# A change to a kernel

A Trainium2 kernel in Tile for eight cores. Each change is traced through the code before it is run; then its result is given, and at the end why.

## The inputs

From the reference program:

~~~python
kernel_name = 'mk_flamingo_gated_d2_seqx_r8_74ca0c'
~~~

The reference program's inputs, by name, type and shape, before any split over the cores:

~~~text
x: bfloat16 [128, 64, 128]
ctx_1024: bfloat16 [128, 64, 128]
g_xattn: bfloat16 [2]
g_ffn: bfloat16 [2]
L0_xattn_Wq: bfloat16 [128, 128]
L0_xattn_bq: bfloat16 [128]
L0_xattn_Wk: bfloat16 [128, 128]
L0_xattn_bk: bfloat16 [128]
L0_xattn_Wv: bfloat16 [128, 128]
L0_xattn_bv: bfloat16 [128]
L0_xattn_Wo: bfloat16 [128, 128]
L0_xattn_bo: bfloat16 [128]
L0_ffn_W1: bfloat16 [8, 128, 512]
L0_ffn_b1: bfloat16 [8, 512]
L0_ffn_W2: bfloat16 [8, 512, 128]
L0_ffn_b2: bfloat16 [8, 128]
L1_xattn_W_vk: bfloat16 [128, 128]
L1_xattn_b_vk: bfloat16 [128]
L1_xattn_W_lk: bfloat16 [128, 128]
L1_xattn_b_lk: bfloat16 [128]
L1_xattn_W_vv: bfloat16 [128, 128]
L1_xattn_b_vv: bfloat16 [128]
L1_xattn_W_lv: bfloat16 [128, 128]
L1_xattn_b_lv: bfloat16 [128]
L1_ffn_gate_w: bfloat16 [8, 128]
L1_ffn_gate_bias: bfloat16 [8]
L1_ffn_w1: bfloat16 [8, 128, 128]
L1_ffn_w3: bfloat16 [8, 128, 128]
L1_ffn_w2: bfloat16 [8, 128, 128]
L1_ffn_sw1: bfloat16 [256, 128]
L1_ffn_sw3: bfloat16 [256, 128]
L1_ffn_sw2: bfloat16 [128, 256]
~~~

## The kernel

This version passes the check below.

~~~python
import concourse.tile as tile
from concourse import bass, mybir
from concourse.libnrt import PhysicalAddress, logical_to_physical_core_id
from concourse.kernels.custom_comms.operand import get_peer_info
from concourse.masks import make_identity
BF = mybir.dt.bfloat16
F32 = mybir.dt.float32
I32 = mybir.dt.int32
ACT = mybir.ActivationFunctionType
ALU = mybir.AluOpType
AX = mybir.AxisListType
NG = 4
T = 2
NE = 8
def input_shard_spec():
    s = (("core_a", "core_b", "hbm"), None, None)
    return {"x": s, "ctx_1024": s}
def kernel(tc, ins, outs):
    nc = tc.nc
    out = outs[0][:, :, :]
    ins = {k: v[(slice(None),) * len(v.shape)] for k, v in ins.items()}
    with (
        nc.allow_low_precision("bf16 operands, fp32 accumulation"),
        tc.sbuf_pool(name="const", bufs=1) as cp,
        tc.sbuf_pool(name="work", bufs=2) as wp,
        tc.sbuf_pool(name="res", bufs=1) as rp,
        tc.psum_pool(name="ps", bufs=2) as pp,
        tc.tile_pool(name="scr", bufs=1, space=bass.MemoryType.DRAM) as dp,
    ):
        xg, cg = [], []
        xr = ins["x"].flatten_outer_dims().rearrange("(g t p) c -> g p t c", g=NG, p=128)
        cr = ins["ctx_1024"].flatten_outer_dims().rearrange("(g t p) c -> g p t c", g=NG, p=128)
        for g in range(NG):
            xt = rp.tile([128, T, 128], BF, name=f"x{g}")
            ct = rp.tile([128, T, 128], BF, name=f"c{g}")
            xg.append(xt)
            cg.append(ct)
        def load_group(g):
            nc.sync.dma_start(out=xg[g][:], in_=xr[g])
            nc.sync.dma_start(out=cg[g][:], in_=cr[g])
        def wtile(shape, name, dt=BF):
            return cp.tile(shape, dt, name=name)
        nat = wtile([128, 8, 128], "nat")
        names = ["L0_xattn_Wq", "L0_xattn_Wk", "L0_xattn_Wv", "L0_xattn_Wo",
                 "L1_xattn_W_vk", "L1_xattn_W_lk", "L1_xattn_W_vv", "L1_xattn_W_lv"]
        load_group(0)
        for i, n in enumerate(names[:4]):
            nc.scalar.dma_start(out=nat[:, i, :], in_=ins[n])
        brow = wtile([128, 3, 128], "brow")
        nc.vector.memzero(brow[:])
        bvraw = wtile([1, 128], "bvraw")
        nc.sync.dma_start(out=brow[0:1, 0, :], in_=ins["L0_xattn_bq"].unsqueeze(0))
        nc.sync.dma_start(out=brow[0:1, 1, :], in_=ins["L0_xattn_bk"].unsqueeze(0))
        nc.sync.dma_start(out=bvraw[:], in_=ins["L0_xattn_bv"].unsqueeze(0))
        brow2 = wtile([128, 3, 128], "brow2")
        nc.vector.memzero(brow2[:])
        for i, n in enumerate(["L0_xattn_bo", "L1_xattn_b_vv", "L1_xattn_b_lv"]):
            nc.sync.dma_start(out=brow2[0:1, i, :], in_=ins[n].unsqueeze(0))
        gts = wtile([128, 4], "gts")
        nc.sync.dma_start(out=gts[:, 0:2], in_=ins["g_xattn"].partition_broadcast(128))
        nc.sync.dma_start(out=gts[:, 2:4], in_=ins["g_ffn"].partition_broadcast(128))
        load_group(1)
        W1 = wtile([128, NE, 512], "W1")
        W1r = wtile([128, NE, 512], "W1r")
        W2 = wtile([128, NE, 4, 128], "W2")
        b2p = wtile([128, T, 128], "b2p")
        nc.vector.memzero(b2p[:])
        nc.gpsimd.dma_start(out=W1[:], in_=ins["L0_ffn_W1"].rearrange("e c f -> c e f"))
        nc.gpsimd.dma_start(out=W1r[:], in_=ins["L0_ffn_W1"][:, 0, :].partition_broadcast(128))
        nc.gpsimd.dma_start(out=W2[:], in_=ins["L0_ffn_W2"].rearrange("e (k p) o -> p e k o", p=128))
        for t in range(T):
            nc.sync.dma_start(out=b2p[t:2 * NE:2, t, :], in_=ins["L0_ffn_b2"])
        load_group(2)
        load_group(3)
        for i, n in enumerate(names[4:]):
            nc.sync.dma_start(out=nat[:, 4 + i, :], in_=ins[n])
        bcol = wtile([128, 2], "bcol")
        nc.sync.dma_start(out=bcol[:, 0:1], in_=ins["L1_xattn_b_lk"].unsqueeze(1))
        nc.sync.dma_start(out=bcol[:, 1:2], in_=ins["L1_xattn_b_vk"].unsqueeze(1))
        gwn = wtile([128, 128], "gwn")
        nc.vector.memzero(gwn[:])
        nc.sync.dma_start(out=gwn[0:8, :], in_=ins["L1_ffn_gate_w"])
        gbias = wtile([128, NE], "gbias")
        nc.sync.dma_start(out=gbias[:], in_=ins["L1_ffn_gate_bias"].partition_broadcast(128))
        NX = NE + 2
        w1n = wtile([128, NX, 128], "w1n")
        w3n = wtile([128, NX, 128], "w3n")
        w2n = wtile([128, NX, 128], "w2n")
        nc.sync.dma_start(out=w1n[:, 0:NE, :], in_=ins["L1_ffn_w1"].rearrange("e i d -> i e d"))
        nc.sync.dma_start(out=w3n[:, 0:NE, :], in_=ins["L1_ffn_w3"].rearrange("e i d -> i e d"))
        nc.sync.dma_start(out=w2n[:, 0:NE, :], in_=ins["L1_ffn_w2"].rearrange("e d i -> d e i"))
        nc.sync.dma_start(out=w1n[:, NE:, :], in_=ins["L1_ffn_sw1"].rearrange("(s i) d -> i s d", i=128))
        nc.sync.dma_start(out=w3n[:, NE:, :], in_=ins["L1_ffn_sw3"].rearrange("(s i) d -> i s d", i=128))
        nc.sync.dma_start(out=w2n[:, NE:, :], in_=ins["L1_ffn_sw2"].rearrange("d (s i) -> d s i", i=128))
        ident = wtile([128, 128], "ident")
        make_identity(nc, ident[:])
        E0 = wtile([128, 128], "E0")
        nc.vector.memzero(E0[:])
        nc.vector.memset(E0[0:1, :], 1.0)
        BIG = 1.0e30
        ind = wtile([128, 128], "ind")
        nc.vector.memzero(ind[:])
        nc.vector.memset(ind[0:1, 0:64], 1.0)
        nc.vector.memset(ind[32:33, 64:128], 1.0)
        neg = wtile([128, 128], "neg")
        nc.vector.memzero(neg[:])
        nc.vector.memset(neg[0:1, 64:128], -BIG)
        nc.vector.memset(neg[32:33, 0:64], -BIG)
        iota9 = wtile([128, T, 9], "iota9", F32)
        for j in range(9):
            nc.gpsimd.memset(iota9[:, :, j:j + 1], float((j + 7) % 8))
        mhalf = wtile([128, T], "mhalf", F32)
        nc.gpsimd.memset(mhalf[:], -0.5)
        Mpad, Gpad = [], []
        for g in range(NG):
            Mt = wtile([128, 128], f"Mpad{g}")
            Gt = wtile([128, 128], f"Gpad{g}")
            nc.gpsimd.memset(Mt[:], 0.0)
            nc.gpsimd.memset(Gt[:], 0.0)
            Mpad.append(Mt)
            Gpad.append(Gt)
        land = wtile([128, 8, 2 * NG, 128], "land")
        nc.gpsimd.memset(land[:].bitcast(F32), 0.0)
        tg = wtile([128, 4], "tg", F32)
        nc.scalar.activation(tg[:], gts[:], ACT.Tanh)
        nc.vector.tensor_scalar(tg[:, 2:3], tg[:, 2:3], 0.5, None, op0=ALU.mult)
        def mm(o, lhsT, rhs, start=True, stop=True):
            return nc.tensor.matmul(o, lhsT=lhsT, rhs=rhs, start=start, stop=stop, skip_group_check=True)
        def psum(tag, shape=None, dt=F32, bufs=None):
            return pp.tile(shape, dt, name=tag, tag=tag, bufs=bufs)
        def transpose_w(dst_ap, src_aps, evac):
            n = len(src_aps)
            pt = psum("mm", [128, 4, 128], BF)
            for i, s in enumerate(src_aps):
                nc.tensor.transpose(pt[:, i, :], s, ident[:])
            evac(dst_ap, pt[:, 0:n, :])
        def acopy(o, i):
            nc.scalar.activation(o, i, ACT.Copy)
        def vcopy(o, i):
            nc.vector.tensor_copy(o, i)
        wqkvT = wtile([128, 3, 128], "wqkvT")
        woT = wtile([128, 128], "woT")
        pt = psum("mm", [128, 4, 128], BF)
        for i in range(4):
            nc.tensor.transpose(pt[:, i, :], nat[:, i, :], ident[:])
        nc.vector.tensor_copy(wqkvT[:, 0:2, :], pt[:, 0:2, :])
        nc.vector.tensor_copy(wqkvT[:, 2, :].rearrange("p (d e) -> p e d", d=8),
                              pt[:, 2, :].rearrange("p (e d) -> p e d", d=8))
        nc.vector.tensor_copy(woT[:], pt[:, 3, :])
        nc.vector.tensor_copy(brow[0:1, 2, :].rearrange("p (d e) -> p e d", d=8),
                              bvraw[:].rearrange("p (e d) -> p e d", d=8))
        def layernorm(xin, xn_out, tag):
            st = wp.tile([128, T, 6], F32, name=f"st{tag}")
            mv = wp.tile([128, T, 2], F32, name=f"mv{tag}")
            for t in range(T):
                nc.vector.bn_stats(st[:, t, :], xin[:, t, :])
            for t in range(T):
                nc.vector.bn_aggr(mv[:, t, :], st[:, t, :])
            rs = wp.tile([128, T], F32, name=f"rs{tag}")
            nc.gpsimd.tensor_scalar(rs[:], mv[:, :, 1], 1e-5, None, op0=ALU.add)
            nc.gpsimd.tensor_tensor(rs[:], rs[:], mhalf[:], op=ALU.pow)
            for t in range(T):
                nc.vector.tensor_scalar(xn_out[:, t, :], xin[:, t, :], mv[:, t, 0:1], rs[:, t:t + 1],
                                        op0=ALU.subtract, op1=ALU.mult)
            return mv, rs
        def transpose2(src, name, evac=None, bufs=None):
            pt = psum("mm", [128, T, 128], BF)
            for t in range(T):
                nc.tensor.transpose(pt[:, t, :], src[:, t, :], ident[:])
            o = wp.tile([128, T, 128], BF, name=name, bufs=bufs)
            (evac or acopy)(o[:], pt[:])
            return o
        x1s, x2s, x3s, ctxTs = {}, {}, {}, {}
        def stage_attn0(g):
            x = xg[g]
            xn = wp.tile([128, T, 128], BF, name="xn1")
            layernorm(x, xn, "a")
            xnT = transpose2(xn, "xnT1")
            ctxT = rp.tile([128, T, 128], BF, name=f"ctxT{g}")
            pt = psum("mm", [128, T, 128], BF)
            for t in range(T):
                nc.tensor.transpose(pt[:, t, :], cg[g][:, t, :], ident[:])
            acopy(ctxT[:], pt[:])
            ctxTs[g] = ctxT
            qkv = wp.tile([128, T, 384], BF, name="qkv")
            for t in range(T):
                pq = psum("mm", [128, 384])
                mm(pq[:], E0[:], brow[:].rearrange("p a b -> p (a b)"), True, False)
                mm(pq[:, 0:128], xnT[:, t, :], wqkvT[:, 0, :], False, False)
                mm(pq[:, 128:384], ctxT[:, t, :], wqkvT[:, 1:3, :].rearrange("p a b -> p (a b)"), False, True)
                acopy(qkv[:, t, :], pq[:])
            P1 = wp.tile([128, T, 256, 8], BF, name="P1")
            for t in range(T):
                q = qkv[:, t, 0:128].rearrange("p (h d) -> p h d", d=8).unsqueeze(2).to_broadcast([128, 16, 16, 8])
                k = qkv[:, t, 128:256].rearrange("p (e d) -> p e d", d=8).unsqueeze(1).to_broadcast([128, 16, 16, 8])
                nc.vector.tensor_tensor(P1[:, t].rearrange("p (h e) d -> p h e d", e=16), q, k, op=ALU.mult)
            S = psum("att", [128, T * 256])
            for d in range(8):
                mm(S[:], ident[:], P1[:, :, :, d], d == 0, d == 7)
            nmx = wp.tile([128, T * 16], BF, name="nmx")
            nc.vector.tensor_reduce(nmx[:], S[:].rearrange("p (h e) -> p h e", e=16), axis=AX.X, op=ALU.max, negate=True)
            mm(S[:].rearrange("p (h e) -> p h e", e=16), ident[:],
               nmx[:].unsqueeze(2).to_broadcast([128, T * 16, 16]), False, True)
            P2 = wp.tile([128, T * 16, 9, 16], BF, name="P2")
            nc.scalar.activation(P2[:, :, 8, :], S[:].rearrange("p (h e) -> p h e", e=16), ACT.Exp,
                                 scale=float(8.0 ** -0.5))
            for t in range(T):
                a = P2[:, t * 16:(t + 1) * 16, 8, :].unsqueeze(2).to_broadcast([128, 16, 8, 16])
                v = qkv[:, t, 256:384].rearrange("p (d e) -> p d e", e=16).unsqueeze(1).to_broadcast([128, 16, 8, 16])
                nc.vector.tensor_tensor(P2[:, t * 16:(t + 1) * 16, 0:8, :], a, v, op=ALU.mult)
            AV = psum("att", [128, T * 16, 9])
            for e in range(16):
                mm(AV[:], ident[:], P2[:, :, :, e], e == 0, e == 15)
            ri = wp.tile([128, T * 16], F32, name="ri")
            nc.vector.reciprocal(ri[:], AV[:, :, 8])
            cx = wp.tile([128, T, 128], BF, name="cx")
            nc.vector.tensor_tensor(cx[:].rearrange("p t (h d) -> p (t h) d", d=8), AV[:, :, 0:8],
                                    ri[:].unsqueeze(2).to_broadcast([128, T * 16, 8]), op=ALU.mult)
            cxT = transpose2(cx, "cxT")
            po = psum("mm", [128, T, 128])
            mm(po[:], E0[:], brow2[:, 0, :].unsqueeze(1).to_broadcast([128, T, 128]), True, False)
            for t in range(T):
                mm(po[:, t, :], cxT[:, t, :], woT[:], False, t == T - 1)
            x1 = rp.tile([128, T, 128], F32, name=f"x1_{g}")
            nc.vector.scalar_tensor_tensor(x1[:], po[:], tg[:, 0:1], x[:], op0=ALU.mult, op1=ALU.add)
            x1s[g] = x1
        def bcast_rows(src_pad, name, g):
            pt = psum("mm", [128, 128], BF)
            nc.tensor.transpose(pt[:], src_pad[:], ident[:])
            MT = wp.tile([128, 128], BF, name=f"{name}T")
            acopy(MT[:], pt[:])
            scr = dp.tile([16, 128], BF, name=f"{name}scr{g}")
            nc.sync.dma_start(out=scr[:], in_=MT[0:16, :])
            B = wp.tile([128, NE, T, 128], BF, name=f"{name}B")
            nc.sync.dma_start(out=B[:].rearrange("p e t k -> p (e t k)"), in_=scr[:].rearrange("s k -> (s k)").partition_broadcast(128))
            return MT, B
        def setup_ffn0():
            nc.vector.tensor_tensor(W1[:], W1[:], W1r[:], op=ALU.subtract)
            nc.sync.dma_start(out=W1[0:1, :, :], in_=ins["L0_ffn_b1"].unsqueeze(0))
        def stage_ffn0(g):
            x1 = x1s[g]
            xn = wp.tile([128, T, 128], BF, name="xn2")
            mv, rs = layernorm(x1, xn, "b")
            V = nc.vector
            s = wp.tile([128, T], F32, name="hs")
            V.tensor_tensor(s[:], x1[:, :, 0], x1[:, :, 1], op=ALU.add)
            V.scalar_tensor_tensor(s[:], mv[:, :, 0], -2.0, s[:], op0=ALU.mult, op1=ALU.add)
            V.tensor_tensor(s[:], s[:], rs[:], op=ALU.mult)
            a = wp.tile([128, T], F32, name="ha")
            V.scalar_tensor_tensor(a[:], s[:], -1.0, s[:], op0=ALU.mult, op1=ALU.max)
            r = wp.tile([128, T], F32, name="hr")
            V.tensor_scalar(r[:], a[:], 8388608.0, None, op0=ALU.add)
            V.tensor_scalar(r[:], r[:], 8388608.0, None, op0=ALU.subtract)
            V.tensor_tensor(a[:], r[:], a[:], op=ALU.is_gt)
            V.tensor_tensor(r[:], r[:], a[:], op=ALU.subtract)
            V.tensor_scalar(s[:], s[:], 0.0, 2.0, op0=ALU.is_ge, op1=ALU.mult)
            V.scalar_tensor_tensor(s[:], s[:], -1.0, r[:], op0=ALU.add, op1=ALU.mult)
            mi = wp.tile([128, T], I32, name="hm")
            V.tensor_scalar(mi[:], s[:], 16.0, None, op0=ALU.add)
            V.tensor_scalar(mi[:], mi[:], 7, None, op0=ALU.bitwise_and)
            E9 = wp.tile([128, T, 9], F32, name="E9")
            V.tensor_tensor(E9[:], iota9[:], mi[:].unsqueeze(2).to_broadcast([128, T, 9]), op=ALU.is_equal)
            V.tensor_tensor(Mpad[g][:, 0:16].rearrange("p (e t) -> p t e", t=T), E9[:, :, 0:8], E9[:, :, 1:9], op=ALU.add)
            nc.gpsimd.memset(xn[:, :, 0:1], 1.0)
            xnT = transpose2(xn, "xnT2")
            MT, MB = bcast_rows(Mpad[g], "M", g)
            xe = wp.tile([128, NE, T, 128], BF, name="xe")
            V.tensor_tensor(xe[:], xnT[:].unsqueeze(1).to_broadcast([128, NE, T, 128]), MB[:], op=ALU.mult)
            acc = psum("acc", [128, T, 128], bufs=1)
            for t in range(T):
                mm(acc[:, t, :], MT[:], b2p[:, t, :], t == 0, False)
            n = 0
            for e in range(NE):
                for c2 in range(2):
                    z = psum("z", [128, 2, T, 128], bufs=3)
                    for c in range(2):
                        mm(z[:, c], W1[:, e, (c2 * 2 + c) * 128:(c2 * 2 + c + 1) * 128], xe[:, e])
                    h = wp.tile([128, 2, T, 128], BF, name="h", bufs=4)
                    if n % 3 == 2:
                        V.tensor_scalar(h[:], z[:], 0.0, None, op0=ALU.max)
                    else:
                        nc.scalar.activation(h[:], z[:], ACT.Relu)
                    n += 1
                    for c in range(2):
                        for t in range(T):
                            mm(acc[:, t, :], h[:, c, t, :], W2[:, e, c2 * 2 + c, :], False,
                               e == NE - 1 and c2 == 1 and c == 1 and t == T - 1)
            x2 = rp.tile([128, T, 128], F32, name=f"x2_{g}")
            V.scalar_tensor_tensor(x2[:], acc[:], tg[:, 2:3], x1[:], op0=ALU.mult, op1=ALU.add)
            x2s[g] = x2
        Mf = wtile([128, 128], "Mf")
        ub = wtile([128, 128], "ub")
        wb = wtile([128, 1], "wb", F32)
        wvvT = wtile([128, 2, 128], "wvvT")
        def setup_x1():
            sc = float(128.0 ** -0.5)
            pf = psum("mm", [128, 130])
            mm(pf[:, 0:128], nat[:, 5, :], nat[:, 4, :])
            mm(pf[:, 128:129], nat[:, 4, :], bcol[:, 0:1])
            mm(pf[:, 129:130], nat[:, 5, :], bcol[:, 1:2])
            nc.vector.tensor_scalar(Mf[:], pf[:, 0:128], sc, None, op0=ALU.mult)
            nc.vector.tensor_scalar(wb[:], pf[:, 128:129], sc, None, op0=ALU.mult)
            nc.vector.tensor_scalar(ub[:], pf[:, 129:130].to_broadcast([128, 128]), sc, None, op0=ALU.mult)
            transpose_w(wvvT[:], [nat[:, 6, :], nat[:, 7, :]], vcopy)
        lastexp = []
        def stage_x1(g):
            x2 = x2s[g]
            ctxT = ctxTs[g]
            xn = wp.tile([128, T, 128], BF, name="xn3")
            layernorm(x2, xn, "c")
            xnT = transpose2(xn, "xnT3")
            pk = psum("mm", [128, T, 128])
            mm(pk[:], Mf[:], ctxT[:])
            kf = wp.tile([128, T, 128], BF, name="kf")
            nc.scalar.activation(kf[:], pk[:], ACT.Identity, bias=wb[:])
            S = psum("att", [128, T, 128])
            for t in range(T):
                mm(S[:, t, :], ind[:], neg[:], True, False)
                mm(S[:, t, :], ub[:], ctxT[:, t, :], False, False)
                mm(S[:, t, :], xnT[:, t, :], kf[:, t, :], False, True)
            pv = psum("mm", [128, T, 128])
            mm(pv[:], E0[:], brow2[:, 1, :].unsqueeze(1).to_broadcast([128, T, 128]), True, False)
            for t in range(T):
                mm(pv[:, t, :], xnT[:, t, :], wvvT[:, 0, :], False, t == T - 1)
            vv = wp.tile([128, T, 128], BF, name="vv")
            acopy(vv[:], pv[:])
            nm = wp.tile([128, T], F32, name="nm")
            nc.vector.tensor_reduce(nm[:], S[:], axis=AX.X, op=ALU.max, negate=True)
            ex = wp.tile([128, T, 128], BF, name="ex")
            sm = wp.tile([128, T], F32, name="sm")
            for t in range(T):
                nc.scalar.activation(ex[:, t, :], S[:, t, :], ACT.Exp, bias=nm[:, t:t + 1], accum_out=sm[:, t:t + 1])
            nc.vector.reciprocal(sm[:], sm[:])
            at = wp.tile([128, T, 128], BF, name="at")
            for t in range(T):
                nc.vector.tensor_scalar(at[:, t, :], ex[:, t, :], sm[:, t:t + 1], None, op0=ALU.mult)
            pn = psum("mm", [128, T, 128])
            mm(pn[:], E0[:], brow2[:, 2, :].unsqueeze(1).to_broadcast([128, T, 128]), True, False)
            for t in range(T):
                mm(pn[:, t, :], ctxT[:, t, :], wvvT[:, 1, :], False, False)
            for t in range(T):
                mm(pn[:, t, :], at[:, t, :], vv[:, t, :], False, t == T - 1)
            vp = wp.tile([128, T, 128], BF, name="vp")
            acopy(vp[:], pn[:])
            atT = transpose2(at, "atT")
            po = psum("att", [128, T, 128])
            for t in range(T):
                mm(po[:, t, :], atT[:, t, :], vp[:, t, :])
            x3 = rp.tile([128, T, 128], F32, name=f"x3_{g}")
            nc.vector.scalar_tensor_tensor(x3[:], po[:], tg[:, 1:2], x2[:], op0=ALU.mult, op1=ALU.add)
            x3s[g] = x3
        gwT = wtile([128, 128], "gwT")
        w1T = wtile([128, NX, 128], "w1T")
        w3T = wtile([128, NX, 128], "w3T")
        w2T = wtile([128, NX, 128], "w2T")
        def setup_ffn1():
            transpose_w(gwT[:].unsqueeze(1), [gwn[:]], vcopy)
            i = 0
            for dst, src in ((w1T, w1n), (w3T, w3n), (w2T, w2n)):
                for a in range(0, NX, 4):
                    b = min(NX, a + 4)
                    transpose_w(dst[:, a:b, :], [src[:, j, :] for j in range(a, b)], acopy if i % 2 else vcopy)
                    i += 1
        xn4Ts, GBs = {}, {}
        def stage_router(g):
            x3 = x3s[g]
            V = nc.vector
            xn = wp.tile([128, T, 128], BF, name="xn4")
            layernorm(x3, xn, "d")
            xnT = transpose2(xn, "xnT4", bufs=NG)
            xn4Ts[g] = xnT
            pl = psum("mm", [128, T, NE])
            for t in range(T):
                mm(pl[:, t, :], xnT[:, t, :], gwT[:, 0:NE])
            mx = wp.tile([128, T], F32, name="gmx")
            V.tensor_reduce(mx[:], pl[:], axis=AX.X, op=ALU.max)
            lg = wp.tile([128, T, NE], F32, name="glg")
            V.tensor_tensor(lg[:], pl[:], mx[:].unsqueeze(2).to_broadcast([128, T, NE]), op=ALU.subtract)
            ei = nc.scalar.activation(lg[:], lg[:], ACT.Exp)
            lastexp.append(ei)
            sm = wp.tile([128, T], F32, name="gsm")
            V.tensor_reduce(sm[:], lg[:], axis=AX.X, op=ALU.add)
            V.reciprocal(sm[:], sm[:])
            V.tensor_tensor(lg[:], lg[:], sm[:].unsqueeze(2).to_broadcast([128, T, NE]), op=ALU.mult)
            sb = wp.tile([128, T, NE], F32, name="gsb")
            V.tensor_tensor(sb[:], lg[:], gbias[:].unsqueeze(1).to_broadcast([128, T, NE]), op=ALU.add)
            m8 = wp.tile([128, T, 8], F32, name="gm8")
            for t in range(T):
                V.max(m8[:, t, :], sb[:, t, :])
            V.tensor_tensor(sb[:], sb[:], m8[:, :, 1:2].to_broadcast([128, T, NE]), op=ALU.is_ge)
            V.tensor_tensor(Gpad[g][:, 0:16].rearrange("p (e t) -> p t e", t=T), sb[:], lg[:], op=ALU.mult)
            _, GB = bcast_rows(Gpad[g], "G", g)
            xgt = wp.tile([128, NE, T, 128], BF, name="xgt", bufs=NG)
            V.tensor_tensor(xgt[:], xnT[:].unsqueeze(1).to_broadcast([128, NE, T, 128]), GB[:], op=ALU.mult)
            GBs[g] = xgt
        def stage_ffn1(g):
            xnT, xgt, x3 = xn4Ts[g], GBs[g], x3s[g]
            acc = psum("acc", [128, T, 128], bufs=1)
            first = True
            order = list(range(NE, NX, 2)) + list(range(0, NE, 2))
            for e in order:
                h1 = psum("z", [128, 2, T, 128], bufs=3)
                h3 = psum("z", [128, 2, T, 128], bufs=3)
                for c in range(2):
                    mm(h1[:, c], w1T[:, e + c, :], xnT[:])
                for c in range(2):
                    mm(h3[:, c], w3T[:, e + c, :], xnT[:] if e >= NE else xgt[:, e + c])
                si = wp.tile([128, 2, T, 128], BF, name="si", bufs=3)
                ai = nc.scalar.activation(si[:], h1[:], ACT.Silu)
                tc.add_manual_dep(ai.ins, lastexp[-1].ins.name, mybir.DependencyInfo(
                    mybir.DependencyClass.NoSync, mybir.DependencyReason.DATA), reason="one table switch")
                hh = wp.tile([128, 2, T, 128], BF, name="hh", bufs=3)
                nc.vector.tensor_tensor(hh[:], h3[:], si[:], op=ALU.mult)
                for c in range(2):
                    for t in range(T):
                        mm(acc[:, t, :], hh[:, c, t, :], w2T[:, e + c, :], first,
                           e == order[-1] and c == 1 and t == T - 1)
                        first = False
            fo = rp.tile([128, T, 128], BF, name=f"fo{g}")
            nc.vector.scalar_tensor_tensor(fo[:], acc[:], tg[:, 3:4], x3[:], op0=ALU.mult, op1=ALU.add)
            return fo
        for g in range(NG):
            stage_attn0(g)
            if g == 0:
                setup_ffn0()
            stage_ffn0(g)
            if g == 0:
                setup_x1()
            stage_x1(g)
            if g == 0:
                setup_ffn1()
            stage_router(g)
        orr = out.flatten_outer_dims().rearrange("(r n p) c -> p r n c", r=8, p=128)
        with tc.collective(replica_groups=[list(range(8))], shared_outs=[land[:]], sems=NG) as cc:
            for g in range(NG):
                fo = stage_ffn1(g)
                nc.sync.dma_start(out=orr[:, 0, T * g:T * g + T, :], in_=fo[:])
                for arm in tc.SwitchCoreId([mybir.EngineType.Pool]):
                    r = arm.logical % 8
                    root = arm.logical - r
                    if r == 0:
                        if g == 0:
                            cc.wait_entry_barrier(synchronizes=[land[:]])
                        total = 0
                        for k in range(1, 8):
                            src = PhysicalAddress.from_phys(logical_to_physical_core_id(root + k, arm.node_id_4, trn_type="TRN2"))
                            total += bin(get_peer_info(src, arm.pa).peer_dma_mask).count("1")
                        cc.wait_inc(cc.sems[g], total, acquire=[land[:, :, T * g:T * g + T, :]])
                    else:
                        dst = PhysicalAddress.from_phys(logical_to_physical_core_id(root, arm.node_id_4, trn_type="TRN2"))
                        info = get_peer_info(arm.pa, dst)
                        cc.remote_dma(land[:, r, T * g:T * g + T, :], fo[:], remote_sem=cc.sems[g],
                                      pid=info.peer_pid, routing_id=info.peer_routing_id,
                                      dma_engine_mask=info.peer_dma_mask)
                for t in range(T):
                    eng = nc.sync if t else nc.scalar
                    eng.dma_start(out=orr[:, 1:8, T * g + t, :], in_=land[:, 1:8, T * g + t, :])
~~~

## The check

Each version is built for the chip and then run in the instruction-level simulator with its race detector on. The run must end, and the outputs must be finite and agree with the reference within bounds. A version can fail by a data race, a semaphore race, a deadlock, NaN or inf, wrong values, a read of memory that it has not written, or a refusal by the build. The simulator fills memory that was never written with NaN and refuses most reads of bytes that still belong to an earlier tile. Tile gives a tile its slot at its first write; tiles of one tag take their slots in the order in which the code first writes them, while other ready work may be reordered; a deadlock over slots is found when the kernel is built. The race detector takes semaphore waits and drains, with what follows from them, as order. Queue order serves between TensorE's matmuls and transposes, except in the row-tile case below; on another engine it does not order a compute instruction's write after an earlier compute instruction's read, whatever the distance. It also counts as data races, when nothing orders them, two engines on one PSUM bank and 32-partition quadrant, reads included; two matmuls from different row tiles of one tiling mode into one bank and quadrant; and two Pool instructions in which different Q7 cores both read or both write the same 16 partitions, the cores being counted from each operand's start partition. A wait on an engine's compute instruction covers its earlier compute instructions. Most reads of SBUF or PSUM bytes last written under another tensor's name are refused, padding included.

## Change 1, to the kernel above

~~~diff
--- before.py
+++ after.py
@@ -157,11 +157,13 @@
             for t in range(T):
                 nc.vector.bn_aggr(mv[:, t, :], st[:, t, :])
             rs = wp.tile([128, T], F32, name=f"rs{tag}")
-            nc.gpsimd.tensor_scalar(rs[:], mv[:, :, 1], 1e-5, None, op0=ALU.add)
-            nc.gpsimd.tensor_tensor(rs[:], rs[:], mhalf[:], op=ALU.pow)
-            for t in range(T):
-                nc.vector.tensor_scalar(xn_out[:, t, :], xin[:, t, :], mv[:, t, 0:1], rs[:, t:t + 1],
-                                        op0=ALU.subtract, op1=ALU.mult)
+            nc.gpsimd.tensor_scalar(rs[:], mv[:, :, 1], 1e-5, -0.5, op0=ALU.add, op1=ALU.pow)
+            yield 1.5
+            for t in range(T):
+                eng = nc.gpsimd if t else nc.vector
+                eng.tensor_scalar(xn_out[:, t, :], xin[:, t, :], mv[:, t, 0:1], rs[:, t:t + 1],
+                                  op0=ALU.subtract, op1=ALU.mult)
+            yield 0.6
             return mv, rs
         def transpose2(src, name, evac=None, bufs=None):
             pt = psum("mm", [128, T, 128], BF)
@@ -174,7 +176,7 @@
         def stage_attn0(g):
             x = xg[g]
             xn = wp.tile([128, T, 128], BF, name="xn1")
-            layernorm(x, xn, "a")
+            yield from layernorm(x, xn, "a")
             xnT = transpose2(xn, "xnT1")
             ctxT = rp.tile([128, T, 128], BF, name=f"ctxT{g}")
             pt = psum("mm", [128, T, 128], BF)
@@ -189,14 +191,17 @@
                 mm(pq[:, 0:128], xnT[:, t, :], wqkvT[:, 0, :], False, False)
                 mm(pq[:, 128:384], ctxT[:, t, :], wqkvT[:, 1:3, :].rearrange("p a b -> p (a b)"), False, True)
                 acopy(qkv[:, t, :], pq[:])
+            yield 2.5
             P1 = wp.tile([128, T, 256, 8], BF, name="P1")
             for t in range(T):
                 q = qkv[:, t, 0:128].rearrange("p (h d) -> p h d", d=8).unsqueeze(2).to_broadcast([128, 16, 16, 8])
                 k = qkv[:, t, 128:256].rearrange("p (e d) -> p e d", d=8).unsqueeze(1).to_broadcast([128, 16, 16, 8])
                 nc.vector.tensor_tensor(P1[:, t].rearrange("p (h e) d -> p h e d", e=16), q, k, op=ALU.mult)
+            yield 2.5
             S = psum("att", [128, T * 256])
             for d in range(8):
                 mm(S[:], ident[:], P1[:, :, :, d], d == 0, d == 7)
+            yield 2.0
             nmx = wp.tile([128, T * 16], BF, name="nmx")
             nc.vector.tensor_reduce(nmx[:], S[:].rearrange("p (h e) -> p h e", e=16), axis=AX.X, op=ALU.max, negate=True)
             mm(S[:].rearrange("p (h e) -> p h e", e=16), ident[:],
@@ -204,18 +209,22 @@
             P2 = wp.tile([128, T * 16, 9, 16], BF, name="P2")
             nc.scalar.activation(P2[:, :, 8, :], S[:].rearrange("p (h e) -> p h e", e=16), ACT.Exp,
                                  scale=float(8.0 ** -0.5))
+            yield 2.0
             for t in range(T):
                 a = P2[:, t * 16:(t + 1) * 16, 8, :].unsqueeze(2).to_broadcast([128, 16, 8, 16])
                 v = qkv[:, t, 256:384].rearrange("p (d e) -> p d e", e=16).unsqueeze(1).to_broadcast([128, 16, 8, 16])
                 nc.vector.tensor_tensor(P2[:, t * 16:(t + 1) * 16, 0:8, :], a, v, op=ALU.mult)
+            yield 2.5
             AV = psum("att", [128, T * 16, 9])
             for e in range(16):
                 mm(AV[:], ident[:], P2[:, :, :, e], e == 0, e == 15)
+            yield 2.2
             ri = wp.tile([128, T * 16], F32, name="ri")
             nc.vector.reciprocal(ri[:], AV[:, :, 8])
             cx = wp.tile([128, T, 128], BF, name="cx")
             nc.vector.tensor_tensor(cx[:].rearrange("p t (h d) -> p (t h) d", d=8), AV[:, :, 0:8],
                                     ri[:].unsqueeze(2).to_broadcast([128, T * 16, 8]), op=ALU.mult)
+            yield 1.0
             cxT = transpose2(cx, "cxT")
             po = psum("mm", [128, T, 128])
             mm(po[:], E0[:], brow2[:, 0, :].unsqueeze(1).to_broadcast([128, T, 128]), True, False)
@@ -224,6 +233,7 @@
             x1 = rp.tile([128, T, 128], F32, name=f"x1_{g}")
             nc.vector.scalar_tensor_tensor(x1[:], po[:], tg[:, 0:1], x[:], op0=ALU.mult, op1=ALU.add)
             x1s[g] = x1
+            yield 2.0
         def bcast_rows(src_pad, name, g):
             pt = psum("mm", [128, 128], BF)
             nc.tensor.transpose(pt[:], src_pad[:], ident[:])
@@ -240,7 +250,7 @@
         def stage_ffn0(g):
             x1 = x1s[g]
             xn = wp.tile([128, T, 128], BF, name="xn2")
-            mv, rs = layernorm(x1, xn, "b")
+            mv, rs = yield from layernorm(x1, xn, "b")
             V = nc.vector
             s = wp.tile([128, T], F32, name="hs")
             V.tensor_tensor(s[:], x1[:, :, 0], x1[:, :, 1], op=ALU.add)
@@ -262,32 +272,42 @@
             V.tensor_tensor(E9[:], iota9[:], mi[:].unsqueeze(2).to_broadcast([128, T, 9]), op=ALU.is_equal)
             V.tensor_tensor(Mpad[g][:, 0:16].rearrange("p (e t) -> p t e", t=T), E9[:, :, 0:8], E9[:, :, 1:9], op=ALU.add)
             nc.gpsimd.memset(xn[:, :, 0:1], 1.0)
+            yield 2.5
             xnT = transpose2(xn, "xnT2")
             MT, MB = bcast_rows(Mpad[g], "M", g)
+            yield 6.0
             xe = wp.tile([128, NE, T, 128], BF, name="xe")
             V.tensor_tensor(xe[:], xnT[:].unsqueeze(1).to_broadcast([128, NE, T, 128]), MB[:], op=ALU.mult)
-            acc = psum("acc", [128, T, 128], bufs=1)
-            for t in range(T):
-                mm(acc[:, t, :], MT[:], b2p[:, t, :], t == 0, False)
-            n = 0
-            for e in range(NE):
+            yield 1.5
+            Ym = wp.tile([128, T, 2, 4, 128], BF, name="Ym")
+            for par in range(2):
+                hs_ = []
                 for c2 in range(2):
                     z = psum("z", [128, 2, T, 128], bufs=3)
                     for c in range(2):
-                        mm(z[:, c], W1[:, e, (c2 * 2 + c) * 128:(c2 * 2 + c + 1) * 128], xe[:, e])
+                        for e in range(par, NE, 2):
+                            mm(z[:, c], W1[:, e, (c2 * 2 + c) * 128:(c2 * 2 + c + 1) * 128], xe[:, e], e < 2, e >= 6)
                     h = wp.tile([128, 2, T, 128], BF, name="h", bufs=4)
-                    if n % 3 == 2:
-                        V.tensor_scalar(h[:], z[:], 0.0, None, op0=ALU.max)
-                    else:
-                        nc.scalar.activation(h[:], z[:], ACT.Relu)
-                    n += 1
-                    for c in range(2):
-                        for t in range(T):
-                            mm(acc[:, t, :], h[:, c, t, :], W2[:, e, c2 * 2 + c, :], False,
-                               e == NE - 1 and c2 == 1 and c == 1 and t == T - 1)
+                    nc.scalar.activation(h[:], z[:], ACT.Relu)
+                    hs_.append(h)
+                    yield 1.2
+                for t in range(T):
+                    Y = psum("z", [128, 4, 128], bufs=3)
+                    for k in range(4):
+                        mm(Y[:], hs_[k // 2][:, k % 2, t, :], W2[:, par::2, k, :], k == 0, k == 3)
+                    msk = Mpad[g][:, par * T + t:2 * NE:2 * T]
+                    V.tensor_tensor(Ym[:, t, par], Y[:], msk.unsqueeze(2).to_broadcast([128, 4, 128]), op=ALU.mult)
+                    yield 1.2
+            acc = psum("mm", [128, T, 128])
+            for t in range(T):
+                mm(acc[:, t, :], MT[:], b2p[:, t, :], t == 0, False)
+            for par in range(2):
+                for k in range(4):
+                    mm(acc[:], ident[:], Ym[:, :, par, k, :], False, par == 1 and k == 3)
             x2 = rp.tile([128, T, 128], F32, name=f"x2_{g}")
             V.scalar_tensor_tensor(x2[:], acc[:], tg[:, 2:3], x1[:], op0=ALU.mult, op1=ALU.add)
             x2s[g] = x2
+            yield 1.5
         Mf = wtile([128, 128], "Mf")
         ub = wtile([128, 128], "ub")
         wb = wtile([128, 1], "wb", F32)
@@ -307,7 +327,7 @@
             x2 = x2s[g]
             ctxT = ctxTs[g]
             xn = wp.tile([128, T, 128], BF, name="xn3")
-            layernorm(x2, xn, "c")
+            yield from layernorm(x2, xn, "c")
             xnT = transpose2(xn, "xnT3")
             pk = psum("mm", [128, T, 128])
             mm(pk[:], Mf[:], ctxT[:])
@@ -318,6 +338,7 @@
                 mm(S[:, t, :], ind[:], neg[:], True, False)
                 mm(S[:, t, :], ub[:], ctxT[:, t, :], False, False)
                 mm(S[:, t, :], xnT[:, t, :], kf[:, t, :], False, True)
+            yield 2.0
             pv = psum("mm", [128, T, 128])
             mm(pv[:], E0[:], brow2[:, 1, :].unsqueeze(1).to_broadcast([128, T, 128]), True, False)
             for t in range(T):
@@ -334,6 +355,7 @@
             at = wp.tile([128, T, 128], BF, name="at")
             for t in range(T):
                 nc.vector.tensor_scalar(at[:, t, :], ex[:, t, :], sm[:, t:t + 1], None, op0=ALU.mult)
+            yield 2.5
             pn = psum("mm", [128, T, 128])
             mm(pn[:], E0[:], brow2[:, 2, :].unsqueeze(1).to_broadcast([128, T, 128]), True, False)
             for t in range(T):
@@ -343,12 +365,14 @@
             vp = wp.tile([128, T, 128], BF, name="vp")
             acopy(vp[:], pn[:])
             atT = transpose2(at, "atT")
+            yield 1.5
             po = psum("att", [128, T, 128])
             for t in range(T):
                 mm(po[:, t, :], atT[:, t, :], vp[:, t, :])
             x3 = rp.tile([128, T, 128], F32, name=f"x3_{g}")
             nc.vector.scalar_tensor_tensor(x3[:], po[:], tg[:, 1:2], x2[:], op0=ALU.mult, op1=ALU.add)
             x3s[g] = x3
+            yield 1.5
         gwT = wtile([128, 128], "gwT")
         w1T = wtile([128, NX, 128], "w1T")
         w3T = wtile([128, NX, 128], "w3T")
@@ -366,7 +390,7 @@
             x3 = x3s[g]
             V = nc.vector
             xn = wp.tile([128, T, 128], BF, name="xn4")
-            layernorm(x3, xn, "d")
+            yield from layernorm(x3, xn, "d")
             xnT = transpose2(xn, "xnT4", bufs=NG)
             xn4Ts[g] = xnT
             pl = psum("mm", [128, T, NE])
@@ -378,6 +402,7 @@
             V.tensor_tensor(lg[:], pl[:], mx[:].unsqueeze(2).to_broadcast([128, T, NE]), op=ALU.subtract)
             ei = nc.scalar.activation(lg[:], lg[:], ACT.Exp)
             lastexp.append(ei)
+            yield 2.5
             sm = wp.tile([128, T], F32, name="gsm")
             V.tensor_reduce(sm[:], lg[:], axis=AX.X, op=ALU.add)
             V.reciprocal(sm[:], sm[:])
@@ -389,10 +414,13 @@
                 V.max(m8[:, t, :], sb[:, t, :])
             V.tensor_tensor(sb[:], sb[:], m8[:, :, 1:2].to_broadcast([128, T, NE]), op=ALU.is_ge)
             V.tensor_tensor(Gpad[g][:, 0:16].rearrange("p (e t) -> p t e", t=T), sb[:], lg[:], op=ALU.mult)
+            yield 2.0
             _, GB = bcast_rows(Gpad[g], "G", g)
+            yield 6.0
             xgt = wp.tile([128, NE, T, 128], BF, name="xgt", bufs=NG)
             V.tensor_tensor(xgt[:], xnT[:].unsqueeze(1).to_broadcast([128, NE, T, 128]), GB[:], op=ALU.mult)
             GBs[g] = xgt
+            yield 1.0
         def stage_ffn1(g):
             xnT, xgt, x3 = xn4Ts[g], GBs[g], x3s[g]
             acc = psum("acc", [128, T, 128], bufs=1)
@@ -419,17 +447,25 @@
             fo = rp.tile([128, T, 128], BF, name=f"fo{g}")
             nc.vector.scalar_tensor_tensor(fo[:], acc[:], tg[:, 3:4], x3[:], op0=ALU.mult, op1=ALU.add)
             return fo
-        for g in range(NG):
-            stage_attn0(g)
+        def stream(g):
+            yield from stage_attn0(g)
             if g == 0:
                 setup_ffn0()
-            stage_ffn0(g)
+            yield from stage_ffn0(g)
             if g == 0:
                 setup_x1()
-            stage_x1(g)
+            yield from stage_x1(g)
             if g == 0:
                 setup_ffn1()
-            stage_router(g)
+            yield from stage_router(g)
+        SKEW = 8.0
+        live = [[g * SKEW, g, stream(g)] for g in range(NG)]
+        while live:
+            s = min(live, key=lambda v: (v[0], v[1]))
+            try:
+                s[0] += next(s[2])
+            except StopIteration:
+                live.remove(s)
         orr = out.flatten_outer_dims().rearrange("(r n p) c -> p r n c", r=8, p=128)
         with tc.collective(replica_groups=[list(range(8))], shared_outs=[land[:]], sems=NG) as cc:
             for g in range(NG):
~~~

### Trace

1. Hunks in order.
   - `layernorm`: two Pool instructions become one; the t=1 normalise moves to Pool; it becomes a generator.
   - `stage_attn0`: yields only, around qkv, P1, S ("att"), P2, AV ("att").
   - `stage_ffn0`: experts are summed by parity into z; new Y (tag "z"), new Ym (work pool); acc moves from tag "acc" to "mm".
   - `stage_x1`, `stage_router`: yields only.
   - Driver: four generators interleaved with `SKEW = 8.0`.

2. `nc.gpsimd.tensor_scalar(rs[:], mv[:, :, 1], 1e-5, -0.5, op0=ALU.add, op1=ALU.pow)`. Are the operands legal? mv and rs are fp32 in SBUF, both scalars are immediates, and no PSUM is touched. The value is (var + 1e-5)^-0.5, as before. `mhalf` is now unread, which harms nothing. The Trainium skill does not say whether Pool takes `pow` as a second scalar op; the removed code ran `pow` on Pool as `tensor_tensor`. A small risk of refusal stays.

3. `eng = nc.gpsimd if t else nc.vector`. xin is `xg[g]` (bf16 SBUF) or x1, x2, x3 (fp32 SBUF), and the pointer scalars `mv[:, t, 0:1]` and `rs[:, t:t + 1]` are both fp32. The page "GPSIMD Engine Reference" warns that consecutive Pool instructions do not order different Q7 cores. Here every operand starts at partition 0, so core k reads in rs the partitions that core k wrote, and rs is a tracked tile whose dependency Tile orders. `nc.gpsimd.memset(xn[:, :, 0:1], 1.0)` follows one DVE and one Pool write of xn; both are tracked. No race.

4. Generator mechanics. `mv, rs = yield from layernorm(x1, xn, "b")` receives the returned pair, and the other callers discard it. The `s` of the driver is in kernel scope, while stage_ffn0 has its own local `s`. `live.remove(s)` finds its own list.

5. Local times of one stream, from the yields:
   - attn0: 0, 1.5, 2.1 (qkv), 4.6 (P1), 7.1 (S), 9.1 (P2), 11.1, 13.6 (AV), 15.8 (cx), 16.8 (x1).
   - ffn0: 18.8, 20.3, 20.9, 23.4 (MT, MB), 29.4 (xe), 30.9 and 32.1 (z, h), 33.3 and 34.5 (Y), 35.7, 36.9, 38.1, 39.3, 40.5 (acc).
   - x1: 42.0, 43.5, 44.1 (S), 46.1, 48.6, 50.1.
   - Router: from 51.6.
   
   Stream g is shifted by 8g.

6. Is a work tag with two slots ever asked for a third live tile? That needs a lifetime above 16. qkv lives 2.1 to 11.1, P1 4.6 to 7.1, P2 9.1 to 13.6, xnT2 and MB 23.4 to 29.4, xe 29.4 to 36.9, Ym 33.3 to 40.5. All are under 16. MT lives from 23.4 to 40.5, because `mm(acc[:, t, :], MT[:], b2p[:, t, :], t == 0, False)` is now at the end. That is 17.1, so this one is over.

7. Following MT. Stream 2 reaches `acopy(MT[:], pt[:])` at 16+23.4 = 39.4; stream 0 reads its MT at 40.5. Stream 2's copy must wait for stream 0's acc matmuls, and meanwhile its pt holds one of two "mm" slots. Does acc need anything stuck behind that copy?
   - From 39.4 to 40.5, stream 3 is at local 15.8 (reciprocal, cx; no "mm") and stream 1 at local 32.1 (z, h; no "mm").
   - In stream 2's segment the earlier "mm" tile, from `transpose2(xn, "xnT2")`, drains by an ACT copy placed ahead of the blocked one. acc is therefore the next "mm" tile and finds that slot.
   - The last Ym of stream 0 is coded at 39.3, before the block. The PE work between, stream 1's z, needs xe, W1 and a z slot whose readers are earlier.
   
   So acc runs, MT is released and the copy goes on, even if every engine kept code order.

8. The same for slot 1: stream 3 copies at 24+23.4 = 47.4, stream 1's acc comes at 48.5. Between them lies stream 2's z at 48.1. Stream 0's pn comes at 48.6, after acc. The cycle does not close here either.

9. "att", two slots. Live spans modulo 8: S 7.1 to 1.1, AV 5.6 to 7.8, x1's S 4.1 to 6.1, po at 2.1 alone. Never more than two overlap. Tag h, four slots: 30.9–34.5, 32.1–34.5, 35.7–39.3, 36.9–39.3; across streams at most three overlap. z and Y are each evacuated in their own segment, and so is every other "mm" tile.

10. PSUM space: mm 2, att 2, z 3 and the acc of `stage_ffn1` 1 make eight banks. Y is 4·128 fp32 = 2 KiB, exactly one bank. Ym is 2·2·4·128·2 = 4 KiB, twice, a small SBUF growth.

11. Is the parity sum right? `iota9` holds 7,0,1,…,7, so M[e] = 1 where mi = e-1 or mi = e (mod 8): experts mi and mi+1, one even and one odd. Per parity a token column of xe is nonzero for one expert, so the sum over e = par, par+2, par+4, par+6 is that expert's pre-activation. Row 0 carries b1 times the mask, so the bias is selected too. Relu after the sum is therefore exact.

12. Accumulation flags. z[:, 0] starts at e = par (`e < 2`) and ends at 6 or 7; only then does z[:, 1] start. Its clear of the bank's bits falls on a finished group, which nothing adds to again. Y starts at k=0, stops at k=3. acc: t=0 clears the bank, t=1 overwrites on clear bits, and all `ident` matmuls add.

13. Mask: `Mpad[g][:, par * T + t:2 * NE:2 * T]` with par=1, t=1 gives 3, 7, 11, 15, the columns e·2+t for e = 1, 3, 5, 7; par=0, t=0 gives 0, 4, 8, 12. `W2[:, par::2, k, :]` gives the same four experts in the same order. `V.tensor_tensor` has one PSUM input and one SBUF input, which the page "PSUM — Partial Sum Buffer" allows. Summing Ym over par and k yields the two experts' outputs. Rounding each to bf16 costs little in a bf16 pipeline.

14. Setup order. `setup_ffn0` runs at 18.8 and W1 is first read at 30.9. `setup_x1` runs at 42.0, and Mf, ub and wvvT are first used at 44.1 or later. `setup_ffn1` runs at 51.6, before any router. `lastexp[-1]` is stream 3's, since it is appended last, so the manual dependency still names the final Exp.

15. Weighing. The riskiest new access is MT's read at 40.5, after stream 2 asks for the slot at 39.4; acc being the next "mm" tile, with its inputs coded earlier, closes it. What is left is acceptance of the Pool `add`/`pow` form and the bf16 rounding of Ym. A pass is expected.

Verdict before the run: it passes the check (chance of passing: 82 in 100).

### Result

The version was refused by the build.

~~~text
AssertionError: tensor_scalar on nc.gpsimd: op0=add and op1=pow must each be one of bypass, add, subtract, mult, max, min, is_equal, is_gt, is_ge, is_le, is_lt, the Pool engine's TENSOR_SCALAR op set (neuron-cc: NCC_IXCG966 "Instruction engine check failed (Pool)"; a bit-vector op pair is a Vector-engine-only form there, NCC_IBIR766). not_equal and the bit-vector ops run on nc.vector.tensor_scalar; divide, pow, mod and abs_max on neither engine's tensor_scalar
~~~

## Trying a fix

Step 2 left this refusal open: `nc.gpsimd.tensor_scalar` with `op0=add` and `op1=pow`. The message lists the Pool set without pow and excludes pow from VectorE's `tensor_scalar` too. The power needs Pool's `tensor_tensor` with `mhalf` again; the other moved `tensor_scalar` uses only subtract and mult, both listed.

~~~diff
--- before.py
+++ after.py
@@ -158,5 +158,6 @@
                 nc.vector.bn_aggr(mv[:, t, :], st[:, t, :])
             rs = wp.tile([128, T], F32, name=f"rs{tag}")
-            nc.gpsimd.tensor_scalar(rs[:], mv[:, :, 1], 1e-5, -0.5, op0=ALU.add, op1=ALU.pow)
+            nc.gpsimd.tensor_scalar(rs[:], mv[:, :, 1], 1e-5, None, op0=ALU.add)
+            nc.gpsimd.tensor_tensor(rs[:], rs[:], mhalf[:], op=ALU.pow)
             yield 1.5
             for t in range(T):
~~~

Both restored instructions were accepted in the passing kernel, and `mhalf` is still allocated and filled. Operands start at partition 0, so each Pool core reads its own partitions of `rs`. No tile or slot is added. What remains is what the refusal may have hidden: the late read of `MT` at 40.5 against the slot request at 39.4, the other interleaved slots, and the bf16 rounding of `Ym`. None shows a closed cycle or a wrong sum. Chance of passing: 85 in 100.

The patched version passed the check.

The run confirms that the split form builds and that nothing behind the refusal fails the check, the `MT` slot and the bf16 rounding of `Ym` included; the patched version was not run on a chip. The patch cures the fault. It gives up one part of the change, the merge of two Pool instructions into one, and keeps the interleaving, the Pool normalise and the parity sums. No other printed line needs mending.

## Why change 1 failed

The deciding rule comes from the message: the builder holds both ops of a Pool `tensor_scalar` to a fixed set. The driver reaches the refused line first for stream 0, in the `layernorm` at the head of `stage_attn0`. Before the change, only the add was in a `tensor_scalar`, with `None` as its second scalar. The power was in a different instruction, Pool's `tensor_tensor` against the tile `mhalf`, which the build accepted.

On a chip. The build refuses this version, so no program exists and nothing reaches a chip.

The trace in hindsight. Step 2 went wrong. It reached the failing line, asked "Are the operands legal?", checked dtypes, memory and value, and then let "the removed code ran `pow` on Pool as `tensor_tensor`" stand in for a check of `tensor_scalar`'s ops. It left "A small risk of refusal", and step 15 still expected a pass. A different instruction's acceptance shows nothing about this one. The printed clue was the passing form: a `tensor_scalar` whose second scalar slot was `None`, followed by a separate `tensor_tensor` against a tile, `mhalf`, filled with the constant -0.5. A whole tile kept for a constant suggests that the immediate form was not available.

Step 15 named the MT slot as the riskiest new access, which was not the deciding one. The patched version keeps the MT lines and the interleaving unchanged, and it passed.

To carry over. When a change gives a `tensor_scalar` a new op, in either place, or moves one to another engine, check both ops against the `tensor_scalar` op set of that engine; `pow` is refused there on both Pool and Vector, though Pool's `tensor_tensor` takes it.
